# A change to a kernel

A Trainium2 kernel in raw Bass for eight cores. Each change is traced through the code before it is run; then its result is given, and at the end why.

## The reference

~~~python
import numpy as np
import jax
import jax.numpy as jnp
def _softmax(x, axis=-1):
    return jax.nn.softmax(x, axis=axis)
def _gelu(x):
    return jax.nn.gelu(x, approximate=True)
def _silu(x):
    return jax.nn.silu(x)
def _sigmoid(x):
    return jax.nn.sigmoid(x)
def _layernorm(x, axis=-1, eps=1e-5):
    m = jnp.mean(x, axis=axis, keepdims=True)
    v = jnp.var(x, axis=axis, keepdims=True)
    return (x - m) / jnp.sqrt(v + eps)
def _scatter_add(tgt, idx, src, axis=0):
    return tgt.at[idx].add(src)
def _segment_sum(src, seg, n):
    return jax.ops.segment_sum(src, seg, n)
kernel_name = 'mk_seq_preln_d1_jaxref_1024_676e24'
def setup_inputs(seed: int = 0):
    np.random.seed(seed)
    _w = jnp.asarray
    def _L0_attn_setup():
        import jax, jax.numpy as jnp
        import numpy as np
        key = jax.random.key(seed)
        k1, k2, k3 = jax.random.split(key, 3)
        B, S, D, N = (2, 2048, 1024, 16)
        H = D // N
        x = jax.random.normal(k1, (B, S, D), dtype=jnp.float32)
        W_qkv = jax.random.normal(k2, (N, D, 3 * H), dtype=jnp.float32) / np.sqrt(D).astype(np.float32)
        W_out = jax.random.normal(k3, (N, H, D), dtype=jnp.float32) / np.sqrt(D).astype(np.float32)
        return {'x': x, 'W_qkv': W_qkv, 'W_out': W_out}
    _L0_attn_in = _L0_attn_setup()
    def _L0_ffn_setup():
        import jax, jax.numpy as jnp
        import numpy as np
        B, S, D = (4, 2048, 1024)
        N_EXPERTS, EXPERT_SIZE = (16, 256)
        WIDTH = N_EXPERTS * EXPERT_SIZE
        key = jax.random.key(seed)
        k_x, k_w1, k_w2, k_g = jax.random.split(key, 4)
        x = jax.random.normal(k_x, (B, S, D), dtype=jnp.float32)
        w1 = jax.random.normal(k_w1, (D, WIDTH), dtype=jnp.float32) / np.sqrt(D).astype(np.float32)
        b1 = jnp.zeros((WIDTH,), dtype=jnp.float32)
        w2 = jax.random.normal(k_w2, (WIDTH, D), dtype=jnp.float32) / np.sqrt(WIDTH).astype(np.float32)
        b2 = jnp.zeros((D,), dtype=jnp.float32)
        return {'x': x, 'w1': w1, 'b1': b1, 'w2': w2, 'b2': b2}
    _L0_ffn_in = _L0_ffn_setup()
    _d = {
        "L0_attn_x": _L0_attn_in["x"],
        "L0_attn_W_qkv": _L0_attn_in["W_qkv"],
        "L0_attn_W_out": _L0_attn_in["W_out"],
        "L0_ffn_w1": _L0_ffn_in["w1"],
        "L0_ffn_b1": _L0_ffn_in["b1"],
        "L0_ffn_w2": _L0_ffn_in["w2"],
        "L0_ffn_b2": _L0_ffn_in["b2"],
    }
    _x0 = _d["L0_attn_x"]
    _d["L0_attn_x"] = jax.random.normal(jax.random.fold_in(jax.random.key(seed), 1), (8, 2048, 1024), dtype=_x0.dtype)
    del _x0
    return _d
def reference(L0_attn_x, L0_attn_W_qkv, L0_attn_W_out, L0_ffn_w1, L0_ffn_b1, L0_ffn_w2, L0_ffn_b2):
    def _L0_attn_ref(x, W_qkv, W_out):
        import jax, jax.numpy as jnp
        import numpy as np
        B, S, D = x.shape
        head_dim = W_qkv.shape[-1] // 3
        qkv = jnp.einsum('bsd,ndh->bnsh', x, W_qkv)
        q, k, v = jnp.split(qkv, 3, axis=-1)
        scale = jnp.asarray(1.0 / np.sqrt(head_dim), dtype=x.dtype)
        attn = jnp.einsum('bnqh,bnkh->bnqk', q, k) * scale
        mask = jnp.asarray(-10000000000.0, dtype=x.dtype) * (1.0 - jnp.tril(jnp.ones((S, S), dtype=x.dtype)))
        attn = jax.nn.softmax(attn + mask, axis=-1)
        out = jnp.einsum('bnqk,bnkh->bnqh', attn, v)
        out = out.reshape(B, -1, S)
        return jnp.einsum('bds,nhd->bsd', out, W_out)
    def _L0_ffn_ref(x, w1, b1, w2, b2):
        import jax, jax.numpy as jnp
        import numpy as np
        B, S, D = (4, 2048, 1024)
        N_EXPERTS, EXPERT_SIZE = (16, 256)
        WIDTH = N_EXPERTS * EXPERT_SIZE
        h = jax.nn.relu(jnp.einsum('bsd,dw->bsw', x, w1) + b1)
        return jnp.einsum('bsw,wd->bsd', h, w2) + b2
    x = L0_attn_x
    x = x + _L0_attn_ref(_layernorm(x, axis=-1), L0_attn_W_qkv, L0_attn_W_out)
    x = x + _L0_ffn_ref(_layernorm(x, axis=-1), L0_ffn_w1, L0_ffn_b1, L0_ffn_w2, L0_ffn_b2)
    return x
~~~

## The kernel

This version passes the check below.

~~~python
import numpy as np
from contextlib import ExitStack
import concourse.bass as bass
import concourse.mybir as mybir
from concourse.bass_utils import run_bass_kernel_spmd
F32 = mybir.dt.float32
BF16 = mybir.dt.bfloat16
AF = mybir.ActivationFunctionType
ALU = mybir.AluOpType
AP = bass.AP
S = 2048
D = 1024
NH = 16
HD = 64
NPAIR = NH // 2
TC = 16
DC = 8
W1N = 4096
NWW = 32
TF = 512
NG = S // TF
EPS = 1e-5
NEG = -1e10
STEPS = [(qb, j) for qb in range(4) for j in range(4 * qb + 4)]
NST = len(STEPS)
NSTEP = NPAIR * NST
NP = 8
NCAST, CAST = 16, 4
STATS0 = {270: (0, 0), 271: (1, 0), 272: (2, 0), 273: (3, 0),
          300: (0, 1), 301: (1, 1), 302: (2, 1), 303: (3, 1)}
PLAG = 2
ORDER = """
    ppfff - fffab ff
    pppppppp ff ffff ab ff pp pppp pppppppp
    ppfff ff fffa bfff ffp pfpppp pppp ppff pppp pp
    pppp ppffff
    ffff aff bfff ffpp fpppp pppp ppfpf pfff pppp fff
    ffpp pff pff pf f ppppppp
""".split()
ORDER_6 = """
    ppf fff fabff pp
    pppppp f ffff ab ff pp pp ppffppp
    ppppppp ff ff fafb ff fpppp ppfp ppp pppp pp
    ppp pppfpp
    - - ab ff pfp pfppfp pppp ppv vpp pppp
    vpppv vp pppv v vpp ppp
""".split()
ORDER_7 = """
    ppvvvvvvvv - ab fffppfpppp
    ppffff fffffa bfff pp pppp ppv vvv vvvv
    pppppp ppff fff fffa bfff ffpp ppfff pp pppp pp
    p pppppvpp
    ppp p v vab - ppvp pppv v pppppp ppv
    pvpp ppppp ppp - - ppppp
""".split()
ORDERS = [ORDER] * (NPAIR - 2) + [ORDER_6, ORDER_7]
assert all(len(o) == NST for o in ORDERS)
def pv_half(i):
    return 2 * (i // 4) + i % 2, i % 4 // 2
def in_order():
    num = {"p": -PLAG, "f": 0, "a": -1, "b": -1, "v": 0}
    end = {"p": 2 * NSTEP, "f": 64 * (NPAIR - 1), "a": 4 * NPAIR, "b": 4 * NPAIR, "v": 32}
    rows = []
    for n in range(NSTEP + 1):
        row = []
        for what in ORDERS[n // NST][n % NST].strip("-") if n < NSTEP else "p" * PLAG + "ab":
            if 0 <= num[what] < end[what]:
                row.append((what, num[what]))
            num[what] += 1
        rows.append(row)
    return rows
ITEMS = in_order()
FILLS = [(w, i // (16 if w == "f" else 8)) for row in ITEMS for w, i in row
         if w == "f" and i % 16 == 0 or w == "v" and i % 8 == 0]
FILL_BEFORE = dict(zip(FILLS[1:], FILLS))
LAST = [n for n in range(NSTEP) if STEPS[n % NST][1] == 4 * STEPS[n % NST][0] + 3]
def step_cols(n):
    pair, si = divmod(n, NST)
    qb, j = STEPS[si]
    qlo = max(128 * j, 512 * qb)
    return pair, qb, j, qlo, 512 * (qb + 1) - qlo, qlo - 512 * qb
def build_program():
    nc = bass.Bass("TRN2", target_bir_lowering=False)
    x_d = nc.dram_tensor("x", [S, D], F32, kind="ExternalInput")
    wqk_d = nc.dram_tensor("wqk", [NPAIR, 128, DC * 256], F32, kind="ExternalInput")
    wv_d = nc.dram_tensor("wv", [2, 128, DC * 512], F32, kind="ExternalInput")
    wout_d = nc.dram_tensor("wout", [NH, HD, D], F32, kind="ExternalInput")
    w1_d = nc.dram_tensor("w1", [D, W1N], F32, kind="ExternalInput")
    b1_d = nc.dram_tensor("b1", [128, NWW], F32, kind="ExternalInput")
    w2_d = nc.dram_tensor("w2", [W1N, D], F32, kind="ExternalInput")
    b2_d = nc.dram_tensor("b2", [1, D], F32, kind="ExternalInput")
    identf_d = nc.dram_tensor("identf", [128, 128], F32, kind="ExternalInput")
    maskd_d = nc.dram_tensor("maskd", [128, 290], F32, kind="ExternalInput")
    y_d = nc.dram_tensor("y", [S, D], F32, kind="ExternalOutput")
    w1b_d = nc.dram_tensor("w1b", [8, 128, DC * 512], BF16, kind="Internal")
    w2b_d = nc.dram_tensor("w2b", [128, NWW * D], BF16, kind="Internal")
    with ExitStack() as ctx:
        def sb(name, shape, dt):
            return ctx.enter_context(nc.sbuf_tensor(name, shape, dt))
        def sem(name):
            return ctx.enter_context(nc.semaphore(name))
        x_sb = sb("x_sb", [128, TC, D], F32)
        lnf_sb = sb("lnf_sb", [128, DC, S], BF16)
        wstage = sb("wstage", [128, 8, 1024], BF16)
        identb = sb("identb_sb", [128, 128], BF16)
        maskd = sb("maskd_sb", [128, 290], BF16)
        b1c_sb = sb("b1c_sb", [128, NWW], F32)
        with nc.sbuf_tensor("wqk0_sb", [128, DC * 256], BF16) as wqk0_sb:
            pass
        b2_sb = sb("b2_sb", [128, D], F32)
        wbq_sb = sb("wbq_sb", [128, 4 * NH * 4, 2], F32)
        lntm_sb = sb("lntm_sb", [128, 4, D], BF16)
        bst_sb = sb("bst_sb", [128, 2, 12], F32)
        bst0_sb = sb("bst0_sb", [128, 4, 18], F32)
        bag_sb = sb("bag_sb", [128, 16, 2], F32)
        rsd_sb = sb("rsd_sb", [128, 16, 2], F32)
        rec_sb = sb("rec_sb", [128, 8], F32)
        rw_sb = sb("rw_sb", [128, 8, 2], F32)
        cst_sb = sb("cst_sb", [128, 2], F32)
        actx = ExitStack()
        def asb(name, shape, dt):
            return actx.enter_context(nc.sbuf_tensor(name, shape, dt))
        v_all = asb("v_all", [128, TC, NPAIR, 132], BF16)
        qpair = asb("qpair", [128, 2, S], BF16)
        with nc.sbuf_tensor("k0_sb", [128, S], BF16):
            with nc.sbuf_tensor("wf_sb", [128, 3, 2048], F32) as wf_sb:
                pass
            with nc.sbuf_tensor("wout_sb", [128, DC, D], BF16) as wout_sb:
                pass
        kpair = asb("kpair", [128, 2, S], BF16)
        p_sb = asb("p_sb", [128, NP, 1024], BF16)
        obf_sb = asb("obf_sb", [128, 2, 8, 128], BF16)
        ones_sb = asb("ones_sb", [128, 128], BF16)
        wv7_sb = asb("wv7_sb", [128, DC, 128], BF16)
        wtmp_sb = asb("wtmp_sb", [128, 4 * NH * 4], F32)
        actx.close()
        w2hi_sb = sb("w2hi_sb", [128, 16, D], BF16)
        h1_sb = sb("h1_sb", [128, NWW, TF], BF16)
        lnf2_sb = sb("lnf2_sb", [128, 2, DC, TF], BF16)
        with nc.psum_tensor([128, 8, 1024], BF16) as arenab:
            pass
        arena = ctx.enter_context(nc.psum_tensor([128, 8, 512], F32))
        AR = 8 * 512
        def bankap(b, n=512, row0=0, rows=128):
            return AP(arena, row0 * AR + b * 512, [[AR, rows], [1, n]])
        def w2ap(ww, col):
            if ww < 16:
                return AP(lnf_sb, ww * D + col, [[16 * D, 128], [1, 512]])
            return AP(w2hi_sb, (ww - 16) * D + col, [[16 * D, 128], [1, 512]])
        def slotap(s, dims):
            return AP(wstage, s * 1024, [[8 * 1024, 128]] + dims)
        x_in = [sem(f"x_in{c}") for c in range(TC)]
        cst_in, mask_in, b1_in = sem("cst_in"), sem("mask_in"), sem("b1_in")
        wout_in = [sem(f"wout_in{i}") for i in range(4)]
        wv0_in = [sem(f"wv0_in{i}") for i in range(2)]
        wv1_in, wv7_in = sem("wv1_in"), sem("wv7_in")
        wqk0_in = sem("wqk0_in")
        wqk_in = [sem(f"wqk_in{i}") for i in range(4)]
        w1_cast, w2_cast = sem("w1_cast"), sem("w2_cast")
        w1b_in = [sem(f"w1b_in{i}") for i in range(2)]
        w2b_in = [sem(f"w2b_in{i}") for i in range(4)]
        b2_in, y_out = sem("b2_in"), sem("y_out")
        pe_wb, pe_tp, pe_v, pe_qk = sem("pe_wb"), sem("pe_tp"), sem("pe_v"), sem("pe_qk")
        pe_s, pe_fh, pe_f = sem("pe_s"), sem("pe_fh"), sem("pe_f")
        pe_pvh, pe_pv = sem("pe_pvh"), sem("pe_pv")
        pe_th, pe_t = sem("pe_th"), sem("pe_t")
        pe_vh, pe_vl = sem("pe_vh"), sem("pe_vl")
        pe_f1, pe_f2 = sem("pe_f1"), sem("pe_f2")
        act_qk, act_w = sem("act_qk"), sem("act_w")
        act_rstd, act_lnf, act_v = sem("act_rstd"), sem("act_lnf"), sem("act_v")
        act_p = sem("act_p")
        dve_init, dve_wb, dve_st = sem("dve_init"), sem("dve_wb"), sem("dve_st")
        dve_ln, dve_q, dve_w = sem("dve_ln"), sem("dve_q"), sem("dve_w")
        dve_k, dve_o, dve_t = sem("dve_k"), sem("dve_o"), sem("dve_t")
        dve_v = sem("dve_v")
        dve_h1, dve_y = sem("dve_h1"), sem("dve_y")
        pool_b2, pool_ones = sem("pool_b2"), sem("pool_ones")
        def at(ins, of, value):
            ins._wait_ge(of, value)
            return ins
        def sync(e):
            for c in range(TC):
                if c == 4:
                    e.dma_start(
                        wf_sb[:, 0, :], AP(wqk_d, 0, [[DC * 256, 128], [1, DC * 256]])
                    ).then_inc(wqk0_in, 16)
                    for i in range(2):
                        e.dma_start(
                            wf_sb[:, 1 + i, :], AP(wv_d, 2048 * i, [[DC * 512, 128], [1, 2048]])
                        ).then_inc(wv0_in[i], 16)
                e.dma_start(
                    x_sb[:, c, :], AP(x_d, c * 128 * D, [[D, 128], [1, D]])
                ).then_inc(x_in[c], 16)
            e.dma_start(b1c_sb[:, :], b1_d.ap()).then_inc(b1_in, 16)
            def w1_load(n):
                e.dma_start(
                    slotap(4 * (n % 2), [[1, DC * 512]]),
                    AP(w1b_d, (n % 8) * 128 * DC * 512, [[DC * 512, 128], [1, DC * 512]]),
                ).then_inc(w1b_in[n % 2], 16)
            e.wait_ge(w1_cast, 16 * 32)
            for n in range(2):
                e.wait_ge(pe_f, 24 + 4 * n)
                w1_load(n)
            e.wait_ge(w2_cast, 16 * 32)
            e.wait_ge(pe_vl, 4)
            for i in range(4):
                if i == 2:
                    e.wait_ge(pe_pv, NSTEP)
                buf = lnf_sb if i < 2 else w2hi_sb
                e.dma_start(
                    AP(buf, (i % 2) * 8 * D, [[16 * D, 128], [1, 8 * D]]),
                    AP(w2b_d, i * 8 * D, [[NWW * D, 128], [1, 8 * D]]),
                ).then_inc(w2b_in[i], 16)
            for g in range(NG):
                for n in range(8 * g + 2, min(8 * g + 10, 8 * NG)):
                    e.wait_ge(pe_f1, 4 * (n - 2) + 4)
                    w1_load(n)
                for i in range(8 * g, 8 * g + 8):
                    e.wait_ge(dve_y, i + 1)
                    e.dma_start(
                        AP(y_d, (i // 2) * 128 * D + 512 * (i % 2), [[D, 128], [1, 512]]),
                        x_sb[:, i // 2, 512 * (i % 2):512 * (i % 2) + 512],
                    ).then_inc(y_out, 16)
            e.wait_ge(b1_in, 16)
            for c in range(TC):
                e.wait_ge(x_in[c], 16)
            for i in range(4):
                e.wait_ge(w2b_in[i], 16)
            for i in range(2):
                e.wait_ge(w1b_in[i], 16 * 16)
            e.wait_ge(y_out, 16 * 8 * NG)
        def gpsimd(e):
            e.dma_start(identb[:, :], identf_d.ap()).then_inc(cst_in, 16)
            e.memset(
                AP(v_all, 64, [[TC * NPAIR * 132, 128], [66, TC * NPAIR * 2], [1, 1]]), 1.0
            ).then_inc(pool_ones)
            e.wait_ge(x_in[11], 16)
            e.dma_start(maskd[:, :], maskd_d.ap()).then_inc(mask_in, 16)
            e.dma_start(
                slotap(4, [[384, DC], [1, 384]]),
                AP(wv_d, 128 * DC * 512, [[DC * 512, 128], [512, DC], [1, 384]]),
            ).then_inc(wv1_in, 16)
            e.wait_ge(x_in[TC - 1], 16)
            e.wait_ge(dve_w, 1)
            e.wait_ge(act_w, 2)
            for k in range(4):
                e.dma_start(
                    wout_sb[:, 2 * k:2 * k + 2, :],
                    AP(wout_d, k * 256 * D, [[D, 128], [128 * D, 2], [1, D]]),
                ).then_inc(wout_in[k], 16)
            e.dma_start(
                wv7_sb[:, :, :],
                AP(wv_d, 128 * DC * 512 + 384, [[DC * 512, 128], [512, DC], [1, 128]]),
            ).then_inc(wv7_in, 16)
            for n in range(1, NPAIR):
                if n <= 4:
                    e.wait_ge(pe_v, TC if n <= 2 else 2 * TC)
                else:
                    e.wait_ge(pe_f, 4 * (n - 4))
                e.dma_start(
                    slotap(2 * ((n - 1) % 4), [[1, DC * 256]]),
                    AP(wqk_d, n * 128 * DC * 256, [[DC * 256, 128], [1, DC * 256]]),
                ).then_inc(wqk_in[(n - 1) % 4], 16)
                if n == 4:
                    e.dma_start(b2_sb[:, :], AP(b2_d, 0, [[0, 128], [1, D]])).then_inc(b2_in, 16)
                for i in range(NCAST * max(n - 4, 0), NCAST * max(n - 3, 0)):
                    e.wait_ge(pe_s, CAST * i + 1)
                    if i < 32:
                        k, q = divmod(i, 4)
                        e.dma_start(
                            AP(w1b_d, k * 128 * DC * 512 + 1024 * q,
                               [[DC * 512, 128], [512, 2], [1, 512]]),
                            AP(w1_d, 512 * k + 256 * q * W1N,
                               [[W1N, 128], [128 * W1N, 2], [1, 512]]),
                        ).then_inc(w1_cast, 16)
                    else:
                        e.dma_start(
                            AP(w2b_d, (i - 32) * D, [[NWW * D, 128], [1, D]]),
                            AP(w2_d, (i - 32) * 128 * D, [[D, 128], [1, D]]),
                        ).then_inc(w2_cast, 16)
            e.wait_ge(b2_in, 16)
            for c in range(TC):
                e.wait_ge(dve_ln, TC + 4 * (c // 4) + 4)
                e.tensor_add(x_sb[:, c, :], x_sb[:, c, :], b2_sb[:, :]).then_inc(pool_b2)
            e.wait_ge(cst_in, 16)
            e.wait_ge(mask_in, 16)
            e.wait_ge(w1_cast, 16 * 32)
            e.wait_ge(w2_cast, 16 * 32)
            for i in range(4):
                e.wait_ge(wout_in[i], 16)
            e.wait_ge(wv1_in, 16)
            e.wait_ge(wv7_in, 16)
            for i in range(4):
                e.wait_ge(wqk_in[i], 32 if i < 3 else 16)
        def tensor(e):
            def transposes(buf, bank):
                for dc in range(DC):
                    mm = e.transpose(
                        AP(arenab, bank * 1024 + dc * 128, [[2 * AR, 128], [1, 128]]),
                        lntm_sb[:, buf, dc * 128:(dc + 1) * 128], identb[:, :])
                mm.then_inc(pe_tp)
            def ln1_transposes(c):
                e.wait_ge(dve_ln, c + 1)
                if c >= 2:
                    e.wait_ge(act_lnf, c - 1)
                transposes(c % 4, c % 2)
            def v_half(u):
                h, c = divmod(u, TC)
                if u == TC:
                    e.wait_ge(wv1_in, 16)
                if h == 0:
                    e.wait_ge(act_lnf, c + 1)
                for dc in range(DC):
                    if u == 0 and dc % 4 == 0:
                        e.wait_ge(act_w, dc // 4 + 1)
                    cols = 384 if h else 512
                    mm = e.matmul(
                        bankap(2 + u % 4, cols),
                        lnf_sb[:, dc, c * 128:(c + 1) * 128],
                        AP(wstage, 4 * h * 1024 + dc * cols, [[8 * 1024, 128], [1, cols]]),
                        start=(dc == 0), stop=(dc == DC - 1),
                        skip_group_check=True)
                    if dc == 0 and u >= 4:
                        at(mm, act_v, u - 3)
                mm.then_inc(pe_v)
            def qk_first(m):
                ch, dc = divmod(m, DC)
                g, isk = ch // 2, ch % 2
                if m == 0:
                    e.wait_ge(dve_w, 1)
                if dc == 0:
                    e.wait_ge(act_lnf, 4 * g + 4)
                if dc == 0 and ch >= 2:
                    e.wait_ge(act_qk, ch - 1)
                mm = e.matmul(
                    bankap(6 + isk),
                    wqk0_sb[:, dc * 256 + isk * 128:dc * 256 + isk * 128 + 128],
                    lnf_sb[:, dc, g * 512:(g + 1) * 512],
                    start=(dc == 0), stop=(dc == DC - 1), skip_group_check=True)
                if dc == DC - 1:
                    mm.then_inc(pe_qk)
            def qk(pair, m):
                g, u = divmod(m, 16)
                turn, dc = u // 8, u % 8
                done = 4 * (pair - 1) + g
                if m == 0:
                    e.wait_ge(wqk_in[(pair - 1) % 4], 16 * ((pair - 1) // 4 + 1))
                if u == 0 and done == 0:
                    e.wait_ge(act_qk, 8)
                for isk in range(2):
                    r = 64 * (isk ^ turn)
                    mm = e.matmul(
                        bankap(6 + isk),
                        AP(wstage, r * 8192 + ((pair - 1) % 4) * 2048 + dc * 256 + isk * 128,
                           [[8 * 1024, 64], [1, 128]]),
                        lnf_sb[r:r + 64, dc, g * 512:(g + 1) * 512],
                        start=(u == 0), stop=(u == 15), skip_group_check=True)
                    if u == 0 and done > 0:
                        fill_bank(mm, isk, ("f", done))
                    if u == 8 and isk == 0:
                        at(mm, pe_fh, done + 1)
                if u == 7:
                    mm.then_inc(pe_fh)
                if u == 15:
                    mm.then_inc(pe_f)
            def fill_bank(mm, bank, fill):
                what, i = FILL_BEFORE[fill]
                if what == "v":
                    at(mm, dve_v, i + 1)
                else:
                    at(mm, dve_k if bank else dve_q, i + 1)
            def v_last(m):
                i, q = divmod(m, 8)
                turn, half = q // 4, q % 4 // 2
                if m == 0:
                    e.wait_ge(wv7_in, 16)
                for dc in range(4 * (q % 2), 4 * (q % 2) + 4):
                    for b in range(2):
                        r, c = 64 * (b ^ turn), 4 * i + 2 * b + half
                        mm = e.matmul(
                            AP(arena, (6 + b) * 512 + 128 * half, [[AR, 128], [1, 128]]),
                            lnf_sb[r:r + 64, dc, c * 128:(c + 1) * 128],
                            wv7_sb[r:r + 64, dc, :],
                            start=(q == 0 and dc == 0), stop=(turn == 1 and dc == DC - 1),
                            skip_group_check=True)
                        if q == 0 and dc == 0:
                            fill_bank(mm, b, ("v", i))
                        elif q == 4 and dc == 0 and b == 0:
                            at(mm, pe_vh, i + 1)
                if q == 3:
                    mm.then_inc(pe_vh)
                if q == 7:
                    mm.then_inc(pe_vl)
            def score(n):
                pair, qb, j, qlo, w, off = step_cols(n)
                pr, bank = pair % 2, 2 * (n % 2)
                if j == 0 and pair == 0:
                    e.wait_ge(act_qk, 2 * qb + 2)
                elif j == 0:
                    e.wait_ge(dve_q, 4 * (pair - 1) + qb + 1)
                    e.wait_ge(dve_k, 4 * (pair - 1) + qb + 1)
                for h in range(2):
                    mm = e.matmul(
                        AP(arena, (bank + h) * 512 + off, [[AR, 128], [1, w]]),
                        kpair[h * 64:(h + 1) * 64, pr, j * 128:(j + 1) * 128],
                        qpair[h * 64:(h + 1) * 64, pr, qlo:qlo + w],
                        start=True, stop=True, skip_group_check=True)
                    if h == 0 and n >= 2:
                        at(mm, act_p, n - 1)
                if qlo == 128 * j:
                    if n == 0:
                        e.wait_ge(mask_in, 16)
                    for i in range(2):
                        for h in range(2):
                            mm = e.matmul(
                                AP(arena, (bank + h) * 512 + off + 64 * i, [[AR, 128], [1, 64]]),
                                maskd[h * 64:(h + 1) * 64, 128 * i:128 * i + 128],
                                identb[h * 64:(h + 1) * 64, h * 64:(h + 1) * 64],
                                start=False, stop=True, skip_group_check=True)
                mm.then_inc(pe_s)
            def pv(half):
                n, k = pv_half(half)
                pair, qb, j, _, _, off = step_cols(n)
                turn = k ^ (n // 2 & 1)
                if k == 0 and j == 0 and n > 0:
                    e.wait_ge(dve_t, 4 * pair + qb)
                if k == 0 and j == 4 * qb and pair == NPAIR - 1:
                    e.wait_ge(dve_v, qb + 1)
                for i in range(off // 128, 4):
                    for h in range(2):
                        r = 64 * (h ^ turn)
                        mm = e.matmul(
                            AP(arena, (4 + h) * 512 + 128 * i, [[AR, 128], [1, 65]]),
                            AP(p_sb, r * NP * 1024 + (n % NP) * 1024 + h * 512 + 128 * i - off,
                               [[NP * 1024, 64], [1, 128]]),
                            v_all[r:r + 64, j, pair, 66 * h:66 * h + 65],
                            start=(j == 0 and k == 0 and i == 0),
                            stop=(j == 4 * qb + i and k == 1), skip_group_check=True)
                        if h == 0 and i == off // 128 and k == 0:
                            at(mm, act_p, n + 1)
                        elif h == 0 and i == off // 128 and n % 2 == 0:
                            at(mm, pe_pvh, n + 2)
                mm.then_inc(pe_pv if k else pe_pvh)
            def o_tokens(ep, turn):
                for i in range(4):
                    for h in range(2):
                        r = 64 * (h ^ turn)
                        mm = e.matmul(
                            AP(arena, (4 + h) * 512 + 64 * i + r // 2, [[AR, 128], [1, 32]]),
                            obf_sb[r:r + 64, ep % 2, 4 * h + i, :],
                            maskd[r:r + 64, 256:288],
                            start=(turn == 0 and i == 0), stop=True, skip_group_check=True)
                        if h == 0 and i == 0 and turn == 0:
                            at(mm, dve_o, ep + 1)
                        elif h == 0 and i == 0:
                            at(mm, pe_th, ep + 1)
                mm.then_inc(pe_t if turn else pe_th)
            e.wait_ge(cst_in, 16)
            for c in range(4):
                ln1_transposes(c)
            for m in range(16):
                qk_first(m)
            for u in range(3):
                v_half(u)
            for c in range(4, TC, 2):
                ln1_transposes(c)
                ln1_transposes(c + 1)
                v_half(c - 1)
                v_half(c)
                if c % 4 == 2:
                    for m in range(4 * (c - 2), 4 * (c - 2) + 16):
                        qk_first(m)
            v_half(TC - 1)
            e.wait_ge(dve_init, 1)
            for c in range(TC):
                if c == 12:
                    e.wait_ge(act_lnf, TC)
                    for kc in range(DC):
                        if kc % 2 == 0:
                            e.wait_ge(wout_in[kc // 2], 16)
                        for h in range(2):
                            mm = e.matmul(
                                bankap(h), ones_sb[:, 0:128],
                                wout_sb[:, kc, h * 512:(h + 1) * 512],
                                start=(kc == 0), stop=(kc == DC - 1), skip_group_check=True)
                    mm.then_inc(pe_wb)
                if c == TC - 1:
                    e.wait_ge(dve_wb, 1)
                    score(0)
                v_half(TC + c)
            e.wait_ge(act_v, 2 * TC - 2)
            score(1)
            e.wait_ge(act_v, 2 * TC)
            e.wait_ge(pool_ones, 1)
            for n in range(NSTEP + 1):
                if n + 2 < NSTEP:
                    score(n + 2)
                for what, i in ITEMS[n]:
                    if what == "p":
                        pv(i)
                    elif what == "f":
                        qk(1 + i // 64, i % 64)
                    elif what == "v":
                        v_last(i)
                    else:
                        o_tokens(i, 0 if what == "a" else 1)
            for t in range(4):
                e.wait_ge(dve_ln, TC + t + 1)
                transposes(t, (6, 7, 2, 3)[t])
            for g in range(NG):
                e.wait_ge(act_lnf, TC + 4 * g + 4)
                for ww in range(NWW):
                    n = NWW * g + ww
                    if ww % 4 == 0:
                        e.wait_ge(w1b_in[(n // 4) % 2], 16 * (n // 8 + 1))
                    for dc in range(DC):
                        mm = e.matmul(
                            bankap(ww % 4, TF),
                            AP(wstage, 4 * ((n // 4) % 2) * 1024 + dc * 512 + (ww % 4) * 128,
                               [[8 * 1024, 128], [1, 128]]),
                            lnf2_sb[:, g % 2, dc, :],
                            start=(dc == 0), stop=(dc == DC - 1), skip_group_check=True)
                        if dc == 0 and n >= 4:
                            at(mm, dve_h1, n - 3)
                    mm.then_inc(pe_f1)
                    if g + 1 < NG and ww in (16, 18, 20, 22):
                        t = (ww - 16) // 2
                        if g == 0 and t == 0:
                            e.wait_ge(dve_t, 4 * NPAIR)
                        e.wait_ge(dve_ln, TC + 4 * (g + 1) + t + 1)
                        if t >= 2:
                            e.wait_ge(act_lnf, TC + 4 * (g + 1) + t - 1)
                        transposes(t, 4 + t % 2)
                for i in range(8 * g, 8 * g + 8):
                    c2, dh = (i // 2) % 4, i % 2
                    for ww in range(NWW):
                        if i == 0 and ww % 8 == 0:
                            e.wait_ge(w2b_in[ww // 8], 16)
                        if i == 8 * g and ww >= 28:
                            e.wait_ge(dve_h1, NWW * g + ww + 1)
                        mm = e.matmul(
                            bankap(6 + dh), h1_sb[:, ww, 128 * c2:128 * c2 + 128],
                            w2ap(ww, 512 * dh),
                            start=(ww == 0), stop=(ww == NWW - 1), skip_group_check=True)
                        if ww == 0 and i >= 2:
                            at(mm, dve_y, i - 1)
                    mm.then_inc(pe_f2)
        def scalar(e):
            def rstd(k, i0, n, st):
                at(e.activation(
                    AP(rsd_sb, i0 * 2, [[32, 128], [2, n]]),
                    AP(bag_sb, i0 * 2 + 1, [[32, 128], [2, n]]),
                    AF.Ln, bias=cst_sb[:, 0:1]), dve_st, st)
                e.drain()
                e.activation(
                    AP(rsd_sb, i0 * 2 + 1, [[32, 128], [2, n]]),
                    AP(rsd_sb, i0 * 2, [[32, 128], [2, n]]),
                    AF.Exp, scale=-0.5).then_inc(act_rstd)
            def lnf_evict(idx, dst, bank):
                at(e.activation(
                    dst, AP(arenab, bank * 1024, [[2 * AR, 128], [128, 8], [1, 128]]),
                    AF.Identity), pe_tp, idx + 1).then_inc(act_lnf)
            def ln1_evict(c):
                lnf_evict(c, lnf_sb[:, :, c * 128:c * 128 + 128], c % 2)
            def v_evict(u):
                h, c = divmod(u, TC)
                at(e.activation(
                    AP(v_all, c * NPAIR * 132 + 4 * h * 132,
                       [[TC * NPAIR * 132, 128], [132, 4 - h], [66, 2], [1, HD]]),
                    AP(arena, (2 + u % 4) * 512, [[AR, 128], [128, 4 - h], [64, 2], [1, HD]]),
                    AF.Identity), pe_v, u + 1).then_inc(act_v)
            def qk_evict(ch):
                dst = kpair if ch % 2 else qpair
                g = ch // 2
                e.wait_ge(pe_qk, ch + 1)
                e.activation(
                    dst[:, 0, g * 512:(g + 1) * 512], bankap(6 + ch % 2), AF.Identity
                ).then_inc(act_qk)
            e.wait_ge(dve_init, 2)
            e.activation(cst_sb[:, 1:2], cst_sb[:, 0:1], AF.Ln)
            rstd(0, 0, 2, 2)
            rstd(1, 2, 2, 4)
            for c in range(4):
                ln1_evict(c)
            for i in range(2):
                at(e.activation(
                    slotap(2 * i, [[1, 2048]]), wf_sb[:, 1 + i, :], AF.Identity
                ), wv0_in[i], 16).then_inc(act_w)
            rstd(2, 4, 2, 6)
            qk_evict(0)
            qk_evict(1)
            for u in range(3):
                v_evict(u)
            for c in range(4, TC, 2):
                ln1_evict(c)
                ln1_evict(c + 1)
                v_evict(c - 1)
                if c + 2 < TC:
                    rstd(c // 2 + 1, c + 2, 2, c + 4)
                v_evict(c)
                if c % 4 == 2:
                    qk_evict((c - 2) // 2)
                    qk_evict((c - 2) // 2 + 1)
            v_evict(TC - 1)
            for c in range(TC):
                v_evict(TC + c)
            for n in range(NSTEP):
                _, _, _, _, w, off = step_cols(n)
                if n >= NP:
                    e.wait_ge(pe_pv, n - NP + 1)
                at(e.activation(
                    AP(p_sb, (n % NP) * 1024, [[NP * 1024, 128], [512, 2], [1, w]]),
                    AP(arena, 2 * (n % 2) * 512 + off, [[AR, 128], [512, 2], [1, w]]),
                    AF.Exp, scale=0.125), pe_s, n + 1).then_inc(act_p)
            for g in range(NG):
                rstd(8 + g, 4 * (g % 2), 4, TC + 4 * g + 4)
                for t in range(4):
                    lnf_evict(
                        TC + 4 * g + t, lnf2_sb[:, g % 2, :, t * 128:t * 128 + 128],
                        (6, 7, 2, 3)[t] if g == 0 else 4 + t % 2)
        def vector(e):
            def stats(src, idx):
                pb = idx % 2
                e.drain()
                e.bn_stats(bst_sb[:, pb, 0:6], x_sb[:, src, 0:512])
                e.bn_stats(bst_sb[:, pb, 6:12], x_sb[:, src, 512:1024])
                e.drain()
                e.bn_aggr(bag_sb[:, idx, :], bst_sb[:, pb, :]).then_inc(dve_st)
            def normalize(k, src, idx, buf, used):
                if used > 0:
                    e.wait_ge(pe_tp, used)
                e.drain()
                at(e.tensor_scalar(
                    lntm_sb[:, buf, :], x_sb[:, src, :],
                    bag_sb[:, idx, 0:1], rsd_sb[:, idx, 1:2],
                    op0=ALU.subtract, op1=ALU.mult), act_rstd, k + 1).then_inc(dve_ln)
            def qk_evict(i):
                pair, g = i // 4 + 1, i % 4
                at(e.tensor_copy(
                    qpair[:, pair % 2, g * 512:(g + 1) * 512], bankap(6)
                ), pe_f, i + 1).then_inc(dve_q)
                e.tensor_copy(
                    kpair[:, pair % 2, g * 512:(g + 1) * 512], bankap(7)
                ).then_inc(dve_k)
            def v_evict(i):
                for b in range(2):
                    cp = e.tensor_copy(
                        AP(v_all, ((4 * i + 2 * b) * NPAIR + NPAIR - 1) * 132,
                           [[TC * NPAIR * 132, 128], [NPAIR * 132, 2], [66, 2], [1, HD]]),
                        AP(arena, (6 + b) * 512, [[AR, 128], [128, 2], [64, 2], [1, HD]]))
                    if b == 0:
                        at(cp, pe_vl, i + 1)
                cp.then_inc(dve_v)
            def o_scale(ep):
                pair, qb = divmod(ep, 4)
                at(e.reciprocal(
                    rec_sb[:, :], AP(arena, 4 * 512 + 64, [[AR, 128], [128, 8]])
                ), pe_pv, LAST[ep] + 1)
                e.drain()
                e.tensor_mul(
                    rw_sb[:, :, :], AP(rec_sb, 0, [[8, 128], [1, 8], [0, 2]]),
                    AP(wbq_sb, qb * 128 + pair * 16, [[512, 128], [2, 8], [1, 2]]))
                e.drain()
                e.tensor_mul(
                    AP(obf_sb, (ep % 2) * 1024, [[2048, 128], [128, 8], [64, 2], [1, 64]]),
                    AP(arena, 4 * 512, [[AR, 128], [128, 8], [0, 2], [1, 64]]),
                    AP(rw_sb, 0, [[16, 128], [2, 8], [1, 2], [0, 64]])).then_inc(dve_o)
            def o_add(ep, c0, nc_):
                pair, qb = divmod(ep, 4)
                xs = AP(x_sb, c0 * D + 128 * pair + 16 * qb,
                        [[TC * D, 128], [D, nc_], [64, 2], [1, 16]])
                return at(e.tensor_add(
                    xs, xs, AP(arena, 4 * 512 + c0, [[AR, 128], [1, nc_], [512, 2], [16, 16]])
                ), pe_t, ep + 1)
            def stats0(t, part):
                lo, hi = ((0, 512), (512, 896), (896, D))[part]
                e.bn_stats(bst0_sb[:, t, 6 * part:6 * part + 6], x_sb[:, t, lo:hi])
            e.memset(ones_sb[:, :], 1.0).then_inc(dve_init)
            e.memset(cst_sb[:, 0:1], EPS).then_inc(dve_init)
            for c in range(4):
                e.wait_ge(x_in[c], 16)
                stats(c, c)
            for c in range(4):
                normalize(c // 2, c, c, c, 0)
            at(e.tensor_copy(wqk0_sb[:, :], wf_sb[:, 0, :]), wqk0_in, 16).then_inc(dve_w)
            for i in range(2, 8):
                for c in (2 * i, 2 * i + 1):
                    e.wait_ge(x_in[c], 16)
                    stats(c, c)
                for c in (2 * i, 2 * i + 1):
                    normalize(i, c, c, c % 4, c - 3)
            e.wait_ge(pe_wb, 1)
            for i in range(4):
                cp = e.tensor_copy(
                    AP(wtmp_sb, i * 32 * 256, [[256, 32], [4, NH], [64, 4], [1, 4]]),
                    AP(arena, i * 32 * AR + i, [[AR, 32], [64, NH], [16, 4], [4, 4]]))
            cp.then_inc(dve_wb)
            e.wait_ge(mask_in, 16)
            e.drain()
            e.tensor_mul(
                wbq_sb[:, :, :], AP(wtmp_sb, 0, [[256, 128], [1, 256], [0, 2]]),
                AP(maskd, 288, [[290, 128], [0, 256], [1, 2]]))
            for n in range(NSTEP + 1):
                for what, i in ITEMS[n]:
                    if what == "p" and i % 4 == 3 and pv_half(i)[0] in LAST:
                        o_scale(LAST.index(pv_half(i)[0]))
                    elif what == "f" and i % 16 == 15:
                        qk_evict(i // 16)
                    elif what == "v" and i % 8 == 7:
                        v_evict(i // 8)
                    elif what == "b" and i < 4 * NPAIR - 1:
                        o_add(i, 0, TC).then_inc(dve_t)
                if n in STATS0:
                    stats0(*STATS0[n])
            o_add(4 * NPAIR - 1, 0, 4)
            e.drain()
            for t in range(4):
                stats0(t, 2)
            e.drain()
            for t in range(4):
                e.bn_aggr(bag_sb[:, t, :], bst0_sb[:, t, :]).then_inc(dve_st)
            o_add(4 * NPAIR - 1, 4, TC - 4).then_inc(dve_t)
            for t in range(4):
                normalize(8, t, t, t, TC)
            e.wait_ge(b1_in, 16)
            for g in range(NG):
                i0 = 4 * ((g + 1) % 2)
                for ww in range(NWW):
                    at(e.tensor_scalar(
                        h1_sb[:, ww, :], bankap(ww % 4, TF), b1c_sb[:, ww:ww + 1], 0.0,
                        op0=ALU.add, op1=ALU.max), pe_f1, NWW * g + ww + 1).then_inc(dve_h1)
                    if g + 1 < NG:
                        if ww in (1, 3, 5, 7):
                            t = ww // 2
                            stats(4 * (g + 1) + t, i0 + t)
                        if ww in (11, 12, 13, 14):
                            t = ww - 11
                            normalize(9 + g, 4 * (g + 1) + t, i0 + t, t, TC + 4 * g + 4)
                for i in range(8 * g, 8 * g + 8):
                    c, dh = i // 2, i % 2
                    if dh == 0:
                        e.wait_ge(pool_b2, c + 1)
                    at(e.tensor_add(
                        x_sb[:, c, 512 * dh:512 * dh + 512], bankap(6 + dh),
                        x_sb[:, c, 512 * dh:512 * dh + 512]), pe_f2, i + 1).then_inc(dve_y)
        with nc.Block() as block:
            block.sync(sync)
            block.gpsimd(gpsimd)
            block.tensor(tensor)
            block.vector(vector)
            block.scalar(scalar)
    return nc
def kernel(L0_attn_x, L0_attn_W_qkv, L0_attn_W_out, L0_ffn_w1, L0_ffn_b1,
           L0_ffn_w2, L0_ffn_b2):
    x = np.ascontiguousarray(np.asarray(L0_attn_x, dtype=np.float32))
    wqkv = np.ascontiguousarray(np.asarray(L0_attn_W_qkv, dtype=np.float32))
    wqk = np.ascontiguousarray(
        wqkv[:, :, :128].reshape(NPAIR, 2, DC, 128, 2, HD).transpose(0, 3, 2, 4, 1, 5)
    ).reshape(NPAIR, 128, DC * 256)
    wv = np.ascontiguousarray(
        wqkv[:, :, 128:].reshape(2, NH // 2, DC, 128, HD).transpose(0, 3, 2, 1, 4)
    ).reshape(2, 128, DC * 512)
    wout = np.ascontiguousarray(np.asarray(L0_attn_W_out, dtype=np.float32))
    w1 = np.ascontiguousarray(np.asarray(L0_ffn_w1, dtype=np.float32))
    b1 = np.ascontiguousarray(np.asarray(L0_ffn_b1, dtype=np.float32).reshape(NWW, 128).T)
    w2 = np.ascontiguousarray(np.asarray(L0_ffn_w2, dtype=np.float32))
    b2 = np.ascontiguousarray(np.asarray(L0_ffn_b2, dtype=np.float32)).reshape(1, -1)
    identf = np.eye(128, dtype=np.float32)
    maskd = np.triu(np.full((128, 128), NEG, dtype=np.float32), 1).reshape(2, 64, 128)
    maskd = np.concatenate([np.concatenate([maskd[0], maskd[1]], axis=1)] * 2, axis=0)
    q = np.arange(128)
    pick = (q[:, None] % 64 // 2 == np.arange(32)).astype(np.float32)
    rem = (q[:, None] % 2 == np.arange(2)).astype(np.float32)
    maskd = np.ascontiguousarray(np.concatenate([maskd, pick, rem], axis=1))
    nc = build_program()
    in_maps = []
    for b in range(8):
        in_maps.append({
            "x": np.ascontiguousarray(x[b]),
            "wqk": wqk, "wv": wv, "wout": wout, "w1": w1, "b1": b1,
            "w2": w2, "b2": b2, "identf": identf, "maskd": maskd,
        })
    res = run_bass_kernel_spmd(nc, in_maps, core_ids=list(range(8)))
    out = np.stack([np.asarray(r["y"]) for r in res.results], axis=0)
    return out
~~~

## The check

Each version is built for the chip and then run in the instruction-level simulator with its race detector on. The run must end, and the outputs must be finite and agree with the reference within bounds. A version can fail by a data race, a semaphore race, a deadlock, NaN or inf, wrong values, a read of memory that it has not written, or a refusal by the build. The simulator fills memory that was never written with NaN and refuses most reads of bytes that still belong to an earlier tile.

## Change 1, to the kernel above

~~~diff
--- before.py
+++ after.py
@@ -20,7 +20,6 @@
 TF = 512
 NG = S // TF
 EPS = 1e-5
-NEG = -1e10
 STEPS = [(qb, j) for qb in range(4) for j in range(4 * qb + 4)]
 NST = len(STEPS)
 NSTEP = NPAIR * NST
@@ -73,6 +72,7 @@
 FILLS = [(w, i // (16 if w == "f" else 8)) for row in ITEMS for w, i in row
          if w == "f" and i % 16 == 0 or w == "v" and i % 8 == 0]
 FILL_BEFORE = dict(zip(FILLS[1:], FILLS))
+DIAG = [si for si in range(NST) if STEPS[si][1] >= 4 * STEPS[si][0]]
 LAST = [n for n in range(NSTEP) if STEPS[n % NST][1] == 4 * STEPS[n % NST][0] + 3]
 def step_cols(n):
     pair, si = divmod(n, NST)
@@ -90,7 +90,7 @@
     w2_d = nc.dram_tensor("w2", [W1N, D], F32, kind="ExternalInput")
     b2_d = nc.dram_tensor("b2", [1, D], F32, kind="ExternalInput")
     identf_d = nc.dram_tensor("identf", [128, 128], F32, kind="ExternalInput")
-    maskd_d = nc.dram_tensor("maskd", [128, 290], F32, kind="ExternalInput")
+    maskd_d = nc.dram_tensor("maskd", [128, 162], F32, kind="ExternalInput")
     y_d = nc.dram_tensor("y", [S, D], F32, kind="ExternalOutput")
     w1b_d = nc.dram_tensor("w1b", [8, 128, DC * 512], BF16, kind="Internal")
     w2b_d = nc.dram_tensor("w2b", [128, NWW * D], BF16, kind="Internal")
@@ -103,7 +103,7 @@
         lnf_sb = sb("lnf_sb", [128, DC, S], BF16)
         wstage = sb("wstage", [128, 8, 1024], BF16)
         identb = sb("identb_sb", [128, 128], BF16)
-        maskd = sb("maskd_sb", [128, 290], BF16)
+        maskd = sb("maskd_sb", [128, 162], BF16)
         b1c_sb = sb("b1c_sb", [128, NWW], F32)
         with nc.sbuf_tensor("wqk0_sb", [128, DC * 256], BF16) as wqk0_sb:
             pass
@@ -172,7 +172,7 @@
         dve_init, dve_wb, dve_st = sem("dve_init"), sem("dve_wb"), sem("dve_st")
         dve_ln, dve_q, dve_w = sem("dve_ln"), sem("dve_q"), sem("dve_w")
         dve_k, dve_o, dve_t = sem("dve_k"), sem("dve_o"), sem("dve_t")
-        dve_v = sem("dve_v")
+        dve_v, dve_p = sem("dve_v"), sem("dve_p")
         dve_h1, dve_y = sem("dve_h1"), sem("dve_y")
         pool_b2, pool_ones = sem("pool_b2"), sem("pool_ones")
         def at(ins, of, value):
@@ -407,16 +407,6 @@
                         start=True, stop=True, skip_group_check=True)
                     if h == 0 and n >= 2:
                         at(mm, act_p, n - 1)
-                if qlo == 128 * j:
-                    if n == 0:
-                        e.wait_ge(mask_in, 16)
-                    for i in range(2):
-                        for h in range(2):
-                            mm = e.matmul(
-                                AP(arena, (bank + h) * 512 + off + 64 * i, [[AR, 128], [1, 64]]),
-                                maskd[h * 64:(h + 1) * 64, 128 * i:128 * i + 128],
-                                identb[h * 64:(h + 1) * 64, h * 64:(h + 1) * 64],
-                                start=False, stop=True, skip_group_check=True)
                 mm.then_inc(pe_s)
             def pv(half):
                 n, k = pv_half(half)
@@ -436,7 +426,9 @@
                             v_all[r:r + 64, j, pair, 66 * h:66 * h + 65],
                             start=(j == 0 and k == 0 and i == 0),
                             stop=(j == 4 * qb + i and k == 1), skip_group_check=True)
-                        if h == 0 and i == off // 128 and k == 0:
+                        if h == 0 and i == off // 128 and k == 0 and j >= 4 * qb:
+                            at(mm, dve_p, DIAG.index(n % NST) + 16 * pair + 1)
+                        elif h == 0 and i == off // 128 and k == 0:
                             at(mm, act_p, n + 1)
                         elif h == 0 and i == off // 128 and n % 2 == 0:
                             at(mm, pe_pvh, n + 2)
@@ -448,7 +440,7 @@
                         mm = e.matmul(
                             AP(arena, (4 + h) * 512 + 64 * i + r // 2, [[AR, 128], [1, 32]]),
                             obf_sb[r:r + 64, ep % 2, 4 * h + i, :],
-                            maskd[r:r + 64, 256:288],
+                            maskd[r:r + 64, 128:160],
                             start=(turn == 0 and i == 0), stop=True, skip_group_check=True)
                         if h == 0 and i == 0 and turn == 0:
                             at(mm, dve_o, ep + 1)
@@ -651,6 +643,11 @@
                     if b == 0:
                         at(cp, pe_vl, i + 1)
                 cp.then_inc(dve_v)
+            def mask(n):
+                ps = AP(p_sb, (n % NP) * 1024, [[NP * 1024, 128], [512, 2], [1, 128]])
+                at(e.tensor_tensor(
+                    ps, ps, AP(maskd, 0, [[162, 128], [0, 2], [1, 128]]), op=ALU.min
+                ), act_p, n + 1).then_inc(dve_p)
             def o_scale(ep):
                 pair, qb = divmod(ep, 4)
                 at(e.reciprocal(
@@ -699,8 +696,10 @@
             e.drain()
             e.tensor_mul(
                 wbq_sb[:, :, :], AP(wtmp_sb, 0, [[256, 128], [1, 256], [0, 2]]),
-                AP(maskd, 288, [[290, 128], [0, 256], [1, 2]]))
+                AP(maskd, 160, [[162, 128], [0, 256], [1, 2]]))
             for n in range(NSTEP + 1):
+                if n < NSTEP and n % NST in DIAG:
+                    mask(n)
                 for what, i in ITEMS[n]:
                     if what == "p" and i % 4 == 3 and pv_half(i)[0] in LAST:
                         o_scale(LAST.index(pv_half(i)[0]))
@@ -766,8 +765,7 @@
     w2 = np.ascontiguousarray(np.asarray(L0_ffn_w2, dtype=np.float32))
     b2 = np.ascontiguousarray(np.asarray(L0_ffn_b2, dtype=np.float32)).reshape(1, -1)
     identf = np.eye(128, dtype=np.float32)
-    maskd = np.triu(np.full((128, 128), NEG, dtype=np.float32), 1).reshape(2, 64, 128)
-    maskd = np.concatenate([np.concatenate([maskd[0], maskd[1]], axis=1)] * 2, axis=0)
+    maskd = np.triu(np.full((128, 128), 3.3895313892515355e38, dtype=np.float32))
     q = np.arange(128)
     pick = (q[:, None] % 64 // 2 == np.arange(32)).astype(np.float32)
     rem = (q[:, None] % 2 == np.arange(2)).astype(np.float32)
~~~

### Trace

1. Hunks, in order.
 - `NEG` is removed. `DIAG` lists the step indices with j >= 4*qb.
 - `maskd_d` and `maskd` shrink from 290 to 162 columns.
 - Semaphore `dve_p` is added.
 - `score` loses its four mask matmuls and `e.wait_ge(mask_in, 16)`.
 - `pv` with k == 0 on a diagonal step waits on `dve_p` instead of `act_p`.
 - `o_tokens` reads `maskd` columns 128:160.
 - VectorE gains `mask(n)`, an in-place `tensor_tensor` min on `p_sb` that waits `act_p`.
 - The `wbq_sb` multiply reads column 160 with row pitch 162.
 - `mask(n)` opens row n of the VectorE loop for diagonal steps.
 - Host `maskd` becomes an upper triangle of 3.3895e38 followed by `pick` and `rem`.

2. Mask values. P has keys on partitions and queries on columns, so an entry is kept when query >= key. `np.triu` keeps col >= row and leaves 0 below. P is an exponential, so min(P, 0) = 0 and min(P, 3.39e38) = P. The constant is the largest finite bf16 (0x7F7F), so the casting load on gpsimd yields no inf. The ones column of `v_all` sums the same masked P, so the denominator agrees with the numerator.

3. Does exp overflow without the -1e10? q and k come from normalized x with weights scaled by 1/sqrt(1024), so scores times 0.125 are of order 1. The exponentials stay finite.

4. Which bytes are masked? ACT writes slot n%8 at offsets 0 and 512, w columns each. On a diagonal step `qlo = 128*j`, so the first 128 columns are the diagonal block: j=0, w=512, off=0; j=3, w=128, off=384. The mask pattern `[512, 2], [1, 128]` names those blocks. The mask operand has row pitch 162, a step of 0 for two heads, then 128 columns: inside the tensor. Both SBUF inputs start at partition 0, so the differing-quadrant hazard is absent. Output and first input coincide exactly, and `tensor_tensor` has no 2-port mode, by the Trainium skill's VectorE page, so the split-half overlap trouble does not arise.

5. Column layout: 128 + 32 + 2 = 162. `pick` is 128:160 and `rem` is 160:162, matching both readers. The buffer shrinks by 256 bytes and its row is 324 bytes, a multiple of 4. The overlays after it (among them `wqk0_sb` with `b2_sb`, `wf_sb` with `kpair` and `p_sb`) move together.

6. The removed `mask_in` wait. PE still reads `maskd` in `o_tokens`. VectorE runs `e.wait_ge(mask_in, 16)` before its loop, and `o_scale` raises `dve_o` later; `at(mm, dve_o, ep + 1)` carries the order to PE. The mask op sits after VectorE's own wait. In `score`, the last h=1 matmul now increments `pe_s`, and PE matmuls complete in order, so both heads are covered.

7. Counts on `dve_p`. DIAG = 0-3, 8-11, 20-23, 36-39: 16 entries. For n=0 the wait is 1; for n=23, 12; for n=40, 0+16+1=17; for n=319, 15+112+1=128. VectorE issues masks in increasing n, one increment each. Consistent.

8. Can PE need mask(m) in a row earlier than m? `mask(m)` sits at VectorE row m, while PE has scores up to n+2 in row n. Tally ORDER, with the first two p dropped:
 - row 4: halves 0-7, steps to 3;
 - row 10: halves to 13, step 7;
 - row 11: halves to 21, step 11, equal to its row;
 - row 17: halves to 29, step 15;
 - row 20: half 39, step 19;
 - row 21: halves 40, 41, steps 20, 21;
 - row 22: halves 42-45, steps 22 and 23.

 Half 45 is step 23, k=0, one row early. Deadlock?

9. Follow it. PE stands in row 22 waiting `dve_p` 12. VectorE row 22 holds `mask(22)` and the items "pppp"; half 43 belongs to step 21, not in LAST, so there is no `o_scale`. VectorE goes straight to `mask(23)`, which waits `act_p` 24. `score(23)` was issued in PE row 21. ACT's slot wait is `pe_pv` >= 16, met by step 15's second half, index 31, in row 18. VectorE therefore reaches the mask and PE resumes.

10. The rest of ORDER: row 32 step 33, row 35 step 34, row 36 step 35, row 39 halves 71-77 up to step 39. None is ahead of its row on a diagonal step. ORDER_6: row 4 step 3, row 11 step 8, row 12 step 11, row 22 step 21, row 23 step 23, row 36 step 36, row 38 step 37, row 39 step 39. ORDER_7: row 3 step 3, row 12 step 11, row 23 step 21, row 24 step 23, row 36 step 36, row 39 step 39. No other early case.

11. The reverse direction: VectorE now blocks on `act_p` in row n. Exp(n) needs `score(n)` from PE row n-2 and the second half of step n-8. For 39 that is half 63: ORDER row 32, ORDER_6 row 33, ORDER_7 row 34. For 23, half 31 is in row 18, 19 or 20. For 11, half 7 is in row 4. For step 43 (next pair's 3), half 71 is in row 39 at the latest. PE reaches all of them using VectorE rows below n only. `mask(0)` needs `score(0)`, which needs `dve_wb`, raised before the loop. No cycle.

12. Races on `p_sb`. Exp(n) to mask(n) is closed by `at(..., act_p, n + 1)`. mask(n) to PE: both k=0 halves of an even/odd pair precede their k=1 halves, and PE issues and completes matmuls in order, so the wait on the first matmul covers the rest. `dve_p` implies `act_p`, so the unmasked columns are covered. Reuse by exp(n+8) waits `pe_pv` n+1, after the reads and therefore after the mask. The `w2hi_sb` reload waits `pe_pv` NSTEP, which covers the last mask too.

13. VectorE neighbours: masks share no bytes with `wbq_sb`, `rec_sb`, `obf_sb` or `x_sb`, so no same-engine hazard arises with these. Semaphores grow by one. bf16 min in SBUF is an elementwise VectorE operation.

14. Weighing. No fault found. The riskiest place is row 22, where step 23's first half precedes its mask row; it closes because that row gives VectorE nothing but `mask(22)`. The riskiest access is the in-place write to `p_sb`, closed by `dve_p` in `pv`. The forecast is a pass.

Verdict before the run: it passes the check (chance of passing: 90 in 100).

### Result

The version passed the check.

## Why change 1 passed

A near version produced NaN or inf:

~~~text
NonfiniteError: maskd has 8256 nonfinite elements, 39.81481481481482%
~~~

From that version to this one:

~~~diff
--- before.py
+++ after.py
@@ -699,5 +699,5 @@
                 AP(maskd, 160, [[162, 128], [0, 256], [1, 2]]))
             for n in range(NSTEP + 1):
-                if n % NST in DIAG:
+                if n < NSTEP and n % NST in DIAG:
                     mask(n)
                 for what, i in ITEMS[n]:
@@ -766,5 +766,5 @@
     b2 = np.ascontiguousarray(np.asarray(L0_ffn_b2, dtype=np.float32)).reshape(1, -1)
     identf = np.eye(128, dtype=np.float32)
-    maskd = np.triu(np.full((128, 128), np.inf, dtype=np.float32))
+    maskd = np.triu(np.full((128, 128), 3.3895313892515355e38, dtype=np.float32))
     q = np.arange(128)
     pick = (q[:, None] % 64 // 2 == np.arange(32)).astype(np.float32)
~~~

The nearest place to break is the host table. `ALU.min` needs an upper triangle that never lowers an exponential and a lower triangle of 0, and the natural choice for "no limit" is infinity. The near version used `np.inf` in `np.triu`. An upper triangle of 128 rows with its diagonal has 128*129/2 = 8256 entries, and 8256 of 128*162 = 20736 is 39.81%, exactly the message's count for `maskd`. So the message counts the table itself, not a result of the attention. In arithmetic min(P, inf) is P; what the message shows is that the checker refuses this nonfinite table.

The passing line uses `3.3895313892515355e38`, the largest finite bf16, so the cast into the BF16 `maskd` also stays finite. The other differing line, `n < NSTEP and`, plays no part in this message: without it the last row, n = NSTEP = 320, would call `mask(320)`, whose wait for `act_p` 321 could never be met after 320 exponentials. The near version was stopped by its table, so its run does not show that second fault.

The other risk is order. `mask(n)` waits `act_p` n + 1 and raises `dve_p`; the first half of each diagonal step in `pv` waits `DIAG.index(n % NST) + 16 * pair + 1`. In ORDER the first half of step 23 is issued in row 22, before the row of `mask(23)`. Row 22 gives VectorE no further wait on TensorE, and `score(23)` was issued in row 21, so VectorE moves on and raises 12.

On a chip. No chip run of this version is shown, and a pass in the simulator leaves that open.

The trace in hindsight. The forecast was right. Step 2 decided the value side ("the casting load on gpsimd yields no inf"), and steps 8 to 11 the deadlock question; their row tallies recount correctly for ORDER, ORDER_6 and ORDER_7 with one slip. Step 8 is false in "halves 42-45, steps 22 and 23": halves 42 and 43 are the second halves of steps 20 and 21, and only 44 and 45 are the first halves of 22 and 23. Step 9 itself places half 43 in step 21, so the conclusion stands. Step 12 is also misdirected in naming the `w2hi_sb` reload as a reuse to check: that buffer takes 32768 bytes per partition and `v_all` before it took 33792, so it does not reach `p_sb`. The bytes of `p_sb` go to `h1_sb` and `lnf2_sb`, which are written only after the VectorE loop with the masks. The result settles, for the simulator, that the early wait in row 22 does not deadlock and that the in-place write to `p_sb` is ordered. No step rested on left-out lines.

To carry over. When an additive mask is replaced by a min against a host table, check that every table entry is finite in the source and after the cast to bf16. Check also, row by row, that each new wait in `pv` can be met when the masking instruction sits in a later row of the other engine.
